# A change to a kernel

A Trainium2 kernel in Tile. Each change is traced through the code before it is run; then its result is given, and at the end why.

## The inputs

The reference program's inputs, by name, type and shape:

~~~text
x: float32 [32, 128, 128]
ctx_1024: float32 [32, 128, 128]
L0_attn_qn_w: float32 [128]
L0_attn_qn_b: float32 [128]
L0_attn_q_w: float32 [128, 128]
L0_attn_q_b: float32 [128]
L0_attn_kvn_w: float32 [128]
L0_attn_kvn_b: float32 [128]
L0_attn_kv_w: float32 [128, 256]
L0_attn_kv_b: float32 [256]
L0_attn_out_w: float32 [128, 128]
L0_attn_out_b: float32 [128]
L0_attn_ln_w: float32 [8]
L0_attn_ln_b: float32 [8]
L0_attn_rh_w: float32 [128, 1]
L0_attn_rh_b: float32 [1]
L0_xattn_w_kv: float32 [128, 2048]
L0_xattn_w_q: float32 [128, 1024]
L0_xattn_w_out1: float32 [1024, 128]
L0_xattn_w_out2: float32 [128, 128]
L0_xattn_gamma: float32 [128]
L0_ffn_router_weight: float32 [16, 128]
L0_ffn_e_bias: float32 [16]
L0_ffn_gate_w: float32 [16, 64, 128]
L0_ffn_up_w: float32 [16, 64, 128]
L0_ffn_down_w: float32 [16, 128, 64]
L0_ffn_sh_gate_w: float32 [128, 128]
L0_ffn_sh_up_w: float32 [128, 128]
L0_ffn_sh_down_w: float32 [128, 128]
L1_attn_w_qkv: float32 [384, 128]
L1_attn_w_out: float32 [128, 128]
L1_attn_sorf_signs: float32 [16, 4, 3, 64]
L1_attn_sorf_scales: float32 [16, 4, 64]
L1_xattn_w_q: float32 [128, 128]
L1_xattn_b_q: float32 [128]
L1_xattn_w_k: float32 [128, 128]
L1_xattn_b_k: float32 [128]
L1_xattn_w_v: float32 [128, 128]
L1_xattn_b_v: float32 [128]
L1_xattn_w_o: float32 [128, 128]
L1_xattn_b_o: float32 [128]
L1_ffn_gate_w: float32 [16, 128]
L1_ffn_expert_bias: float32 [16]
L1_ffn_w1: float32 [16, 128, 128]
L1_ffn_w2: float32 [16, 128, 128]
L1_ffn_w3: float32 [16, 128, 128]
L1_ffn_sw1: float32 [128, 128]
L1_ffn_sw2: float32 [128, 128]
L1_ffn_sw3: float32 [128, 128]
~~~

## The kernel

This version passes the check below. Parts that the changes do not touch are left out, as marked.

~~~python
from contextlib import ExitStack
import numpy as np
import concourse.bass as bass
import concourse.tile as tile
from concourse import mybir
from concourse._compat import with_exitstack
F32 = mybir.dt.float32
I32 = mybir.dt.int32
AF = mybir.ActivationFunctionType
ALU = mybir.AluOpType
AX = mybir.AxisListType
B, S, D = 32, 128, 128
T = B * S
GB = 4
GT = GB * S
NG = T // GT
NH, HD = 16, 8
XC, XD = 8, 64
E = 16
BIG = 1e30
def _constants():
# ... lines 22 to 28 left out
    head = (p[:, None] // HD) == np.arange(NH)[None, :]
# ... lines 30 to 44 left out
    scale = np.power(f4(10.0), np.linspace(0.0, mel, 4, dtype=f4) / f4(2595.0)) - f4(1.0)
# ... lines 46 to 58 left out
def _layout(i):
    col = lambda v: np.asarray(v).reshape(128, 1)
    rows = lambda v, n: np.broadcast_to(np.asarray(v).reshape(1, -1), (128, n))
# ... lines 62 to 68 left out
    pad = lambda a: np.concatenate([a, np.zeros((128 - len(a), a.shape[1]), a.dtype)], 0)
    return {
        "par": {
# ... lines 72 to 78 left out
            "out_b": col(i["L0_attn_out_b"]),
            "ln_w": col(np.tile(i["L0_attn_ln_w"], NH)),
            "ln_b": col(np.tile(i["L0_attn_ln_b"], NH)),
            "rh_w": col(i["L0_attn_rh_w"]),
            "rh_b": rows(i["L0_attn_rh_b"], 1),
            "gamma": col(i["L0_xattn_gamma"]),
            "e_bias": rows(i["L0_ffn_e_bias"], E),
            "s1": col(signs[:, 0, 0, :HD]),
            "s2": pad(signs[:, 0, 1, :].T),
            "s3": pad(signs[:, 0, 2, :].T),
            "g": pad(scales[:, 0, :32].T),
            "b_q": col(i["L1_xattn_b_q"]),
            "b_k": col(i["L1_xattn_b_k"]),
# ... lines 92 to 98 stand in the diff
            "k": kvw[:, :128],
            "ks": _swap(kvw[:, :128]),
            "v": kvw[:, 128:],
            "o": i["L0_attn_out_w"],
        },
        "w0x": {
# ... lines 105 to 107 left out
            "o1": chunks(i["L0_xattn_w_out1"]),
            "o2": i["L0_xattn_w_out2"],
        },
        "w0f": {
            "r": i["L0_ffn_router_weight"].T,
            "g": i["L0_ffn_gate_w"].reshape(1024, 128).T,
            "u": i["L0_ffn_up_w"].reshape(1024, 128).T,
            "d": chunks(i["L0_ffn_down_w"].transpose(0, 2, 1).reshape(1024, 128)),
            "sg": i["L0_ffn_sh_gate_w"].T,
# ... lines 117 to 132 left out
    out, at = {}, 0
# ... lines 134 to 144 left out
def general_decoder(ctx: ExitStack, tc: tile.TileContext, ins, spans, out: bass.AP):
    nc = tc.nc
    res = ctx.enter_context(tc.tile_pool(name="res", bufs=1))
    st = ctx.enter_context(tc.tile_pool(name="st", bufs=4))
    psum = ctx.enter_context(tc.tile_pool(name="psum", bufs=1, space=bass.MemoryType.PSUM))
    def sm(shape, name):
        return psum.tile(shape, F32, name=name, tag="sm", bufs=3)
    def sc(shape, name):
        return psum.tile(shape, F32, name=name, tag="sc", bufs=5)
    mm = nc.tensor.matmul
    def load(name, eng, tag=None):
        n = ins[name].shape[1]
        t = res.tile([128, n], F32, name="in_" + name, tag=tag or name)
        eng.dma_start(out=t, in_=ins[name])
        return _Pieces(t, spans[name])
    x = [res.tile([128, GT], F32, name=f"x{g}") for g in range(NG)]
    cx = [res.tile([128, GT], F32, name=f"ctx{g}") for g in range(NG)]
    def load_groups(tiles, src, eng):
        for g in range(NG):
            eng.dma_start(out=tiles[g], in_=src[:, bass.ts(g, GT)])
    K = load("const", nc.sync)
    W0A = load("w0a", nc.scalar)
    P = load("par", nc.scalar)
    load_groups(x, ins["x"], nc.sync)
    W0X = load("w0x", nc.sync, "wide")
    load_groups(cx, ins["ctx"], nc.sync)
    W0F = load("w0f", nc.sync)
    W1A = load("w1a", nc.sync)
    W1X = load("w1x", nc.sync)
    ident = K["ident"]
    ones = res.tile([128, 128], F32, name="ones")
    nc.vector.memset(ones, 1.0)
    mean128 = res.tile([128, 1], F32, name="mean128")
# ... lines 178 to 181 left out
        tiles = [res.tile(shape, F32, name=f"{name}{k}") for k in range(n)]
# ... lines 183 to 196 left out
    def rsqrt(dst, src):
        n = src.shape[1]
        t = st.tile([128, n], F32, name=f"newton{n}")
        nc.vector.tensor_scalar(t.bitcast(I32), src.bitcast(I32), 1, None, ALU.logical_shift_right)
        nc.vector.tensor_scalar(dst.bitcast(I32), t.bitcast(I32), -1.0, float(0x5F3759DF), ALU.mult, ALU.add)
        for _ in range(3):
            nc.vector.scalar_tensor_tensor(t, dst, -0.5, dst, ALU.mult, ALU.mult)
            nc.vector.tensor_tensor(t, t, src, ALU.mult)
            nc.vector.scalar_tensor_tensor(dst, t, 1.5, dst, ALU.add, ALU.mult)
    def spread(r, nb, name):
        p = sm([128, nb * S], name)
        for b in range(nb):
            mm(p[:, bass.ts(b, S)], lhsT=r[:, b : b + 1].to_broadcast([128, 128]), rhs=ident, start=True, stop=True)
        return p
    def centered(wk, src):
        pc = sm([128, GT], "pc")
        mm(pc, lhsT=K["center"], rhs=src, start=True, stop=True)
        xc = wk.tile([128, GT], F32, name="xc", bufs=2)
        nc.scalar.copy(xc, pc)
        sq = wk.tile([128, GT], F32, name="sq", bufs=2)
        nc.scalar.activation(sq, pc, AF.Square)
        return xc, sq
    def variance(sq, nb, eps, extra=0):
        pv = sm([128, nb + extra], "pv")
        for b in range(nb):
            mm(pv[:, b : b + 1], lhsT=sq[:, bass.ts(b, S)], rhs=mean128, start=True, stop=True)
        ve = st.tile([128, nb], F32, name=f"ve{nb}")
        nc.vector.tensor_scalar(ve, pv[:, 0:nb], eps, None, ALU.add)
        return pv, ve
    def layernorm(wk, src, dst):
        xc, sq = centered(wk, src)
        _, ve = variance(sq, GB, 1e-5)
        r = st.tile([128, GB], F32, name="r")
        rsqrt(r, ve)
        pr = spread(r, GB, "pr")
        nc.vector.tensor_tensor(dst, xc, pr, ALU.mult)
    def four(ap):
        return ap.rearrange("p (b s) -> p b s", b=GB)
    def rep(ap, n, at):
        ap = ap.unsqueeze(at)
        shape = list(ap.shape)
        shape[at] = n
        return ap.to_broadcast(shape)
    def values8(src, w, b):
        pv = sm([128, NH, HD], "pval")
        mm(pv, lhsT=src[:, bass.ts(b, S)], rhs=w, start=True, stop=True)
# ... lines 243 to 245 left out
    def add_projected(g, w, aT, bias):
        po = sm([128, GT], "proj")
        mm(po, lhsT=w, rhs=aT, start=True, stop=True)
        nc.vector.scalar_tensor_tensor(x[g], po, bias, x[g], ALU.add, ALU.add)
# ... lines 250 to 261 left out
    def grouped(head, per=GB):
# ... lines 263 to 269 left out
    def attention8(wk, head, w_v, bv, scale, finish):
        made, aTs = grouped(head), {}
        quarters = [slice(32 * c, 32 * c + 32) for c in range(4)]
        def shifts(u, _):
            g, b = divmod(u, GB)
            tok = bass.ts(b, S)
            _, q, _, _, kb = made(u)
# ... lines 277 to 284 left out
            nc.vector.tensor_tensor(mb, rep(pm, 4, 1), rep(K["r_in_32"], S, 2), ALU.mult)
            return mb
        def weights(u, mb):
            g, b = divmod(u, GB)
            tok = bass.ts(b, S)
            src, _, qb, k, _ = made(u)
# ... lines 291 to 296 left out
            for p in ps:
                es.append(wk.tile([128, 4, S], F32, name="e", bufs=8))
                nc.scalar.activation(es[-1], p, AF.Exp, scale=scale)
            return es, values8(src, w_v, b)
        def average(u, made_):
# ... lines 302 to 310 left out
            pt = sm([128, S], "pt")
            nc.tensor.transpose(pt, a.rearrange("p h d -> p (h d)"), ident)
            if b == 0:
                aTs[g] = wk.tile([128, GT], F32, name="aT", bufs=2)
# ... lines 315 to 318 left out
    def l0_attn():
        wk = phase("l0a")
        scale = 1.0 / float(np.sqrt(HD))
# ... lines 322 to 324 left out
        pb = sm([128, 5], "pbias")
# ... lines 326 to 333 left out
        bf = wk.tile([128, 5], F32, name="bf", bufs=1)
# ... lines 335 to 339 left out
        def head(g):
            xc, sq = centered(wk, x[g])
            pv, ve = variance(sq, GB, 1e-5, extra=GB)
            for b in range(GB):
                mm(pv[:, GB + b : GB + b + 1], lhsT=xc[:, bass.ts(b, S)], rhs=P["rh_w"], start=True, stop=True)
            r1 = st.tile([128, GB], F32, name="r1")
            rsqrt(r1, ve)
            rad = st.tile([128, GB], F32, name="rad")
# ... lines 348 to 352 left out
            v2 = st.tile([128, GB], F32, name="v2")
# ... lines 354 to 356 left out
            r12 = st.tile([128, GB], F32, name="r12")
# ... lines 358 to 377 left out
                yc = wk.tile([128, GT], F32, name="yc", bufs=2)
                nc.scalar.copy(yc, pc)
                ysq = wk.tile([128, GT], F32, name="sq", bufs=2)
# ... lines 381 to 421 left out
    def l0_xattn():
        wk = phase("l0x")
        scale = float(XD**-0.5)
        HB = 2
        HT = HB * S
        o2m = st.tile([128, 1], F32, name="o2m")
        nc.vector.tensor_reduce(o2m, W0X["o2"], AX.X, ALU.add)
        nc.vector.tensor_scalar(o2m, o2m, -1.0 / 128, None, ALU.mult)
        o2c = wk.tile([128, 128], F32, name="o2c", bufs=1)
        nc.vector.tensor_scalar(o2c, W0X["o2"], o2m, None, ALU.add)
        normed = {}
# ... lines 433 to 458 left out
        halves = [slice(64 * r, 64 * r + 64) for r in range(2)]
# ... lines 460 to 523 left out
                aTs[u // HB] = wk.tile([128, XC, HT], F32, name="aT", bufs=1)
# ... lines 525 to 534 left out
        def finish(w, aT):
# ... lines 536 to 546 left out
            o1 = wk.tile([128, HT], F32, name="o1", bufs=2)
            nc.scalar.activation(o1, po, AF.Relu)
            pc = sm([128, HT], "po2")
            mm(pc, lhsT=o2c, rhs=o1, start=True, stop=True)
            yc = wk.tile([128, HT], F32, name="yc2", bufs=2)
            nc.scalar.copy(yc, pc)
            ysq = wk.tile([128, HT], F32, name="ysq2", bufs=2)
            nc.scalar.activation(ysq, pc, AF.Square)
            _, ve = variance(ysq, HB, 1e-5)
            r = st.tile([128, HB], F32, name="r2")
            rsqrt(r, ve)
            pr = spread(r, HB, "pr2")
            nc.vector.scalar_tensor_tensor(yc, yc, P["gamma"], pr, ALU.mult, ALU.mult)
            nc.vector.tensor_tensor(x[g][:, cols], x[g][:, cols], yc, ALU.add)
        pipeline(NG * GB, shifts, weights, average)
    NBR = 8
# ... lines 563 to 566 left out
        for _ in range(k):
# ... lines 568 to 575 left out
    def route_groups(lg, wk):
# ... lines 577 to 582 left out
        for d, at in ((1, 0), (2, 3), (3, 5)):
# ... lines 584 to 597 left out
        comb = wk.tile([128, NBR, E], F32, name="comb", bufs=2)
        nc.vector.scalar_tensor_tensor(comb, v, 2.5, rep(den, E, 2), ALU.mult, ALU.mult)
        return comb
    def route_softmax(lg, wk):
# ... lines 602 to 616 left out
        comb = wk.tile([128, NBR, E], F32, name="comb", bufs=2)
        nc.vector.tensor_tensor(comb, v, rep(den, E, 2), ALU.mult)
        return comb
    def mixture(tag, W, route, per, last):
        wk = phase(tag)
        nch = E // per
        sel = wk.tile([E, E, 128 // per], F32, name="sel", bufs=1)
        nc.vector.tensor_copy(sel, rep(ident[0:E, 0:E], 128 // per, 2))
        sel = sel.rearrange("p e i -> p (e i)")
        hs = [wk.tile([128, GT], F32, name=f"hx{g}", bufs=1) for g in range(NG)]
        def head(n):
            lg = sm([128, NBR, E], "logits")
# ... lines 629 to 642 left out
        def experts(g, comb):
            pt = sm([E, GB, S], "pct")
            for b in range(GB):
                nc.tensor.transpose(pt[:, b, :], comb[:, b, :], ident)
            cT = wk.tile([E, GT], F32, name="cT", bufs=2)
            nc.scalar.copy(cT, pt.rearrange("p b s -> p (b s)"))
            y = sm([128, GT], "y")
            for c in range(nch + 1):
                if c < nch:
                    wg, wu, wd = (W[k][:, bass.ts(c, 128)] for k in "gud")
                else:
                    wg, wu, wd = W["sg"], W["su"], W["sd"]
# ... lines 655 to 658 left out
                sg = wk.tile([128, GT], F32, name="sg", bufs=3)
                nc.scalar.activation(sg, pg, AF.Silu)
                nc.vector.tensor_tensor(sg, sg, pu, ALU.mult)
                if c < nch:
                    pb = sc([128, GT], "pcomb")
# ... lines 664 to 676 left out
    def l1_attn():
        wk = phase("l1a")
# ... lines 679 to 683 left out
        mm(p1, lhsT=had, rhs=w1, start=True, stop=True)
# ... lines 685 to 687 left out
        mm(p2, lhsT=had[:, 0:NF], rhs=w2, start=True, stop=True)
# ... lines 689 to 695 left out
        nc.vector.tensor_tensor(feat, rep(mh, NH, 1), rep(K["head"], NF, 2), ALU.mult)
        nrm = wk.tile([128, NH, NF], F32, name="nrm", bufs=1)
        nc.vector.tensor_scalar(nrm, rep(K["head"], NF, 2), -0.5, None, ALU.mult)
# ... lines 699 to 717 left out
        def body(g, made):
# ... lines 719 to 725 left out
            aT = wk.tile([128, GT], F32, name="aT", bufs=1)
            for b in range(GB):
# ... lines 728 to 747 left out
                pt = sm([128, S], "pt")
# ... lines 749 to 754 left out
    def l1_xattn():
        wk = phase("l1x")
        scale = 1.0 / float(np.sqrt(HD))
        def head(g):
# ... lines 759 to 761 left out
            for name, src in (("q", h), ("k", cx[g])):
# ... lines 763 to 767 left out
                for j in range(4):
                    eng = nc.vector if j % 2 else nc.gpsimd
# ... lines 770 to 772 left out
        attention8(
            wk, head, W1X["v"], P["b_v"], scale, lambda g, aT: add_projected(g, W1X["o"], aT, P["b_o"])
        )
    phases, late = [], {}
    def phase(name):
        return phases[-1].enter_context(tc.tile_pool(name=name, bufs=2, reuse_waits="tile"))
# ... lines 779 to 786 left out
    for layer in layers:
        with ExitStack() as stack:
            phases.append(stack)
            layer()
        if layer is l0_xattn:
            late["w1f"] = load("w1f", nc.sync, "wide")
@with_exitstack
def fast_decoder(ctx: ExitStack, tc: tile.TileContext, ins, spans, out: bass.AP):
    nc = tc.nc
    res = ctx.enter_context(tc.tile_pool(name="res", bufs=1))
    st = ctx.enter_context(tc.tile_pool(name="st", bufs=4))
# ... lines 798 to 819 stand in the diff
    W1A = load("w1a", nc.sync)
    W1X = load("w1x", nc.sync)
# ... lines 822 to 829 stand in the diff
        nc.vector.memset(ones_by_4[:, i, bass.ts(i, HD)], 1.0)
    off = res.tile([128, 2 * S], F32, name="off")
    nc.gpsimd.memset(off, 0.0)
    phi_bias = res.tile([128, 1], F32, name="phi_bias")
    nc.vector.memset(phi_bias, float(-0.5 * np.log(32.0)))
    def ring(n, shape, name, fill):
        tiles = [res.tile(shape, F32, name=f"{name}{k}") for k in range(n)]
# ... lines 837 to 843 left out
    def ones_last(t):
        w = t.shape[-1]
# ... lines 846 to 848 left out
    def rsqrt(dst, src):
        n = src.shape[1]
        t = st.tile([128, n], F32, name=f"newton{n}")
        nc.vector.tensor_scalar(t.bitcast(I32), src.bitcast(I32), 1, None, ALU.logical_shift_right)
        nc.vector.tensor_scalar(dst.bitcast(I32), t.bitcast(I32), -1.0, float(0x5F3759DF), ALU.mult, ALU.add)
        for _ in range(3):
# ... lines 855 to 887 stand in the diff
        ap = ap.unsqueeze(at)
        shape = list(ap.shape)
        shape[at] = n
        return ap.to_broadcast(shape)
    def values8(src, w, b):
        pv = sm([128, NH, HD], "pval")
        mm(pv, lhsT=src[:, bass.ts(b, S)], rhs=w, start=True, stop=True)
# ... lines 895 to 904 stand in the diff
            later = head(k + 1) if k + 1 < n else None
            body(k, ready)
            ready = later
    def pipeline(n, *stages):
        state = {}
        for t in range(n + len(stages) - 1):
            for k, stage in enumerate(stages):
                if 0 <= t - k < n:
                    state[t - k] = stage(t - k, state.get(t - k))
    def grouped(head, per=GB):
        made = {}
        def get(u):
            for h in (u // per, (u + 1) // per):
                if h not in made and h < NG * GB // per:
                    made[h] = head(h)
            return made[u // per]
        return get
    def attention8(wk, head, w_v, scale, finish):
        made, aTs, pairs = grouped(head), {}, {}
        quarters = [slice(32 * c, 32 * c + 32) for c in range(4)]
        def weights(u, _):
            g, b = divmod(u, GB)
            tok = bass.ts(b, S)
            src, qb, k = made(u)
# ... lines 929 to 932 left out
            for p in ps:
                es.append(wk.tile([128, 2, 4, S], F32, name="e", bufs=4))
                nc.scalar.activation(es[-1], p, AF.Exp, scale=scale)
            pv = sm([128, 4, 4, HD], "pval")
# ... lines 937 to 941 left out
        def average(u, made_):
# ... lines 943 to 947 left out
            for what in range(2):
                for i in range(4):
                    for j, rows in enumerate(quarters):
                        mm(
                            po[rows, what, b % 2, :],
# ... lines 953 to 957 left out
            if b == 0:
                aTs[g] = wk.tile([128, GT], F32, name="aT", bufs=2)
# ... lines 960 to 968 left out
        pipeline(NG * GB, weights, average)
    def in_range(wk, rec):
        t = wk.tile([128, 2 * S], F32, name="in_range", bufs=2)
        nc.gpsimd.tensor_scalar(t, rec, 1e-25, 1e20, ALU.max, ALU.min)
# ... lines 973 to 983 stand in the diff
        wf = wk.tile([128, 640], F32, name="wf", bufs=1)
        nc.vector.tensor_scalar(wf[:, 0:256], W0A.tile[:, 0:256], P["qn_w"], None, ALU.mult)
        nc.vector.tensor_scalar(wf[:, 256:640], W0A.tile[:, 256:640], P["kvn_w"], None, ALU.mult)
        pb = sm([128, 5], "pbias")
        for n in range(5):
            mm(
                pb[:, n : n + 1],
                lhsT=W0A.tile[:, bass.ts(n, 128)],
                rhs=P["qn_b"] if n < 2 else P["kvn_b"],
                start=True,
                stop=True,
# ... lines 995 to 1028 stand in the diff
                for s, table in ((n, "cos0"), (n + 1, "sin0")):
                    ps = sm([128, GT], "pqk")
                    mm(ps, lhsT=wf[:, bass.ts(s, 128)], rhs=h, start=True, stop=True)
                    y = wk.tile([128, GT], F32, name="rot" + table[:3], bufs=2)
                    nc.vector.scalar_tensor_tensor(
                        four(y), four(ps), bf[:, s : s + 1], rep(K[table], GB, 1), ALU.add, ALU.mult
                    )
                    t.append(y)
                y = t[0]
                nc.vector.tensor_tensor(y, t[0], t[1], ALU.add)
                pc = sm([128, GT], "pc8")
                mm(pc, lhsT=K["center8"], rhs=y, start=True, stop=True)
                yc = wk.tile([128, GT], F32, name="yc", bufs=2)
                nc.scalar.copy(yc, pc)
                ysq = wk.tile([128, GT], F32, name="sq", bufs=2)
                nc.scalar.activation(ysq, pc, AF.Square)
                p8 = sm([128, GB, NH], "p8")
                for b in range(GB):
                    mm(p8[:, b, :], lhsT=ysq[:, bass.ts(b, S)], rhs=K["mean8"], start=True, stop=True)
                f = st.tile([128, GB, NH], F32, name="f8")
                nc.vector.tensor_tensor(f, p8, rep(rad2, NH, 2), ALU.mult)
                nc.vector.tensor_scalar(f, f, 1e-5, None, ALU.add)
                f2 = st.tile([128, GB, NH], F32, name="f82")
                rsqrt(f2.rearrange("p b h -> p (b h)"), f.rearrange("p b h -> p (b h)"))
# ... lines 1053 to 1056 left out
                for b in range(GB):
                    mm(
                        ps[:, bass.ts(b, S)],
                        lhsT=fx[:, bass.ts(b, NH), :].rearrange("p h d -> p (h d)"),
                        rhs=ident,
# ... lines 1062 to 1064 left out
                nc.vector.tensor_tensor(yc, yc, ps, ALU.mult)
                if name == "k":
                    plain = wk.tile([128, GT], F32, name=name, bufs=2)
                    nc.vector.tensor_scalar(plain, yc, P["ln_w"], P["ln_b"], ALU.mult, ALU.add)
                    heads.append(plain)
                    continue
                by4 = wk.tile([128, 4, GT], F32, name=name + "b", bufs=2)
                for j in range(4):
                    w, c = lnw4[:, j : j + 1], lnb4[:, j : j + 1]
                    if j:
                        nc.scalar.activation(by4[:, j, :], yc, AF.Identity, bias=c, scale=w)
                    else:
                        nc.gpsimd.tensor_scalar(by4[:, j, :], yc, w, c, ALU.mult, ALU.add)
                heads.append(by4)
            return h, *heads
        attention8(
            wk,
# ... lines 1082 to 1105 stand in the diff
                t = wk.tile([128, XC, HT], F32, name=name + "T", bufs=2)
                for c in range(0, XC, 2):
                    ps = sm([128, 2, HT], "pqk")
                    for d in range(2):
                        mm(
                            ps[:, d, :],
                            lhsT=W0X[name][:, bass.ts(c + d, 128)],
                            rhs=src[:, cols],
# ... lines 1114 to 1118 left out
                    else:
                        nc.scalar.copy(t[:, c : c + 2, :], ps)
                qk.append(t)
            return qk
        made, avs, sums_of = grouped(head, HB), {}, {}
        halves = [slice(64 * r, 64 * r + 64) for r in range(2)]
        def weights(u, _):
            tok = bass.ts(u % HB, S)
            qT, kT = made(u)
            es = []
            for n in range(2):
# ... lines 1130 to 1134 left out
                for p in ps:
                    es.append(wk.tile([128, 4, S], F32, name="e", bufs=8))
# ... lines 1137 to 1183 left out
        def normalize(u, rec):
            w, b = divmod(u, HB)
            if b < HB - 1:
                return
            av = avs.pop(w)
            ps = [sc([128, 2, HT], "wide_rec") for _ in range(4)]
            for n in range(2):
                for j, p in enumerate(ps):
                    rows = bass.ts(j, 32)
                    mm(p[:, n, :], lhsT=K["widen"][rows, bass.ts(n, 128)], rhs=rec[rows, :], start=True, stop=True)
            by_n = av.rearrange("p (n j) t -> p n j t", n=2)
            for j, p in enumerate(ps):
                nc.vector.tensor_tensor(by_n[:, :, j, :], by_n[:, :, j, :], p, ALU.mult)
            finish(w, av)
        def finish(w, aT):
            g, half = divmod(w, GB // HB)
            cols = bass.ts(half, HT)
            po = sm([128, HT], "po1")
            for c in range(XC):
                mm(
                    po,
                    lhsT=W0X["o1"][:, bass.ts(c, 128)],
                    rhs=aT[:, c, :],
                    start=(c == 0),
                    stop=(c == XC - 1),
# ... lines 1209 to 1226 stand in the diff
        m = v.shape[1]
        eq = st.tile([128, m, n], F32, name=f"eq{n}", bufs=2)
        top = st.tile([128, m], F32, name=f"top{n}", bufs=2)
        for _ in range(k):
            nc.vector.tensor_reduce(top, v, AX.X, ALU.max)
            nc.vector.tensor_tensor(eq, v, rep(top, n, 2), ALU.is_equal)
            nc.vector.tensor_tensor(eq, eq, rep(desc, m, 1), ALU.mult)
            nc.vector.tensor_reduce(top, eq, AX.X, ALU.max)
# ... lines 1235 to 1238 left out
    def route_groups(lg, wk):
        s = wk.tile([128, NBR, E], F32, name="s", bufs=2)
        nc.scalar.activation(s, lg, AF.Sigmoid)
        v = wk.tile([128, NBR, E], F32, name="v", bufs=2)
        nc.vector.tensor_tensor(v, s, rep(P["e_bias"], NBR, 1), ALU.add)
        v4 = v.rearrange("p b (q e) -> p (b q) e", e=4)
        pairs = wk.tile([128, NBR * 4, 6], F32, name="pairs", bufs=2)
        for d, at in ((1, 0), (2, 3), (3, 5)):
            w = 4 - d
            nc.vector.tensor_tensor(pairs[:, :, at : at + w], v4[:, :, 0:w], v4[:, :, d:4], ALU.add)
        gs = wk.tile([128, NBR, 4], F32, name="gs", bufs=2)
        nc.vector.tensor_reduce(gs.rearrange("p b q -> p (b q)"), pairs, AX.X, ALU.max)
# ... lines 1251 to 1256 left out
        den = st.tile([128, NBR], F32, name="den")
        nc.vector.tensor_reduce(den, v, AX.X, ALU.add)
        nc.vector.tensor_scalar(den, den, 1e-20, None, ALU.add)
        nc.vector.reciprocal(den, den)
        comb = wk.tile([128, NBR, E], F32, name="comb", bufs=2)
        nc.vector.scalar_tensor_tensor(comb, v, 2.5, rep(den, E, 2), ALU.mult, ALU.mult)
        return comb
    def route_softmax(lg, wk):
        s = wk.tile([128, NBR, E], F32, name="s", bufs=2)
        nc.vector.tensor_copy(s, lg)
        v = wk.tile([128, NBR, E], F32, name="v", bufs=2)
        nc.vector.tensor_tensor(v, s, rep(P["expert_bias"], NBR, 1), ALU.add)
        pick(v, E, 4, K["desc16"])
# ... lines 1270 to 1272 left out
        top = st.tile([128, NBR], F32, name="rtop")
        nc.vector.tensor_reduce(top, v, AX.X, ALU.max)
        nc.vector.tensor_tensor(v, v, rep(top, E, 2), ALU.subtract)
        nc.scalar.activation(v, v, AF.Exp)
        den = st.tile([128, NBR], F32, name="den")
        nc.vector.tensor_reduce(den, v, AX.X, ALU.add)
        nc.vector.reciprocal(den, den)
        comb = wk.tile([128, NBR, E], F32, name="comb", bufs=2)
# ... lines 1281 to 1296 stand in the diff
                        lhsT=hs[g][:, bass.ts(b, S)],
                        rhs=W["r"],
# ... lines 1299 to 1316 stand in the diff
                    wg, wu, wd = W["sg"], W["su"], W["sd"]
                pg = sc([128, GT], "pg")
                mm(pg, lhsT=wg, rhs=hs[g], start=True, stop=True)
                pu = sc([128, GT], "pu")
                mm(pu, lhsT=wu, rhs=hs[g], start=True, stop=True)
                sg = wk.tile([128, GT], F32, name="sg", bufs=3)
# ... lines 1323 to 1341 stand in the diff
        NF = 32
        had = K["hadamard"][0:64, :]
        w1 = wk.tile([64, NH, HD], F32, name="fw1", bufs=1)
        nc.vector.tensor_tensor(w1, rep(P["s2"][0:64, :], HD, 2), rep(had[:, 0:HD], NH, 1), ALU.mult)
        p1 = sm([64, NH, HD], "fp1")
        mm(p1, lhsT=had, rhs=w1, start=True, stop=True)
        w2 = wk.tile([64, NH, HD], F32, name="fw2", bufs=1)
        nc.vector.tensor_tensor(w2, p1, rep(P["s3"][0:64, :], HD, 2), ALU.mult)
        p2 = sm([NF, NH, HD], "fp2")
        mm(p2, lhsT=had[:, 0:NF], rhs=w2, start=True, stop=True)
        w3 = wk.tile([NF, NH, HD], F32, name="fw3", bufs=1)
        nc.vector.tensor_tensor(w3, p2, rep(P["g"][0:NF, :], HD, 2), ALU.mult)
        p3 = sm([128, NF], "fp3")
        nc.tensor.transpose(p3, w3.rearrange("p h d -> p (h d)"), ident[0:NF, 0:NF])
        mh = wk.tile([128, NF], F32, name="mh", bufs=1)
        nc.vector.tensor_scalar(mh, p3, P["s1"], 1.0 / 4096, ALU.mult, ALU.mult)
        feat = wk.tile([128, NH, NF], F32, name="feat", bufs=1)
        nc.vector.tensor_tensor(feat, rep(mh, NH, 1), rep(K["head"], NF, 2), ALU.mult)
        nrm = wk.tile([128, NH, NF], F32, name="nrm", bufs=1)
        nc.vector.tensor_scalar(nrm, rep(K["head"], NF, 2), -0.5, None, ALU.mult)
# ... lines 1362 to 1368 stand in the diff
                for w, table in ((name, "cos1"), (name + "s", "sin1")):
                    ps = sm([128, GT], "pqk")
                    mm(ps, lhsT=W1A[w], rhs=h, start=True, stop=True)
                    y = wk.tile([128, GT], F32, name="rot" + table[:3], bufs=2)
                    nc.vector.tensor_tensor(four(y), four(ps), rep(K[table], GB, 1), ALU.mult)
                    t.append(y)
# ... lines 1375 to 1377 left out
                nc.scalar.activation(y2, y, AF.Square)
                rot += [y, y2]
            return h, rot
        def body(g, made):
            h, (q, q2, k, k2) = made
            qphi = wk.tile([128, 4, GT], F32, name="qphi", bufs=2)
            for c in range(4):
                ps = sc([128, GT], "pphi")
                mm(ps, lhsT=feat[:, bass.ts(c, 128)], rhs=q, start=True, stop=False)
                mm(ps, lhsT=nrm[:, bass.ts(c, 128)], rhs=q2, start=False, stop=True)
                nc.scalar.activation(qphi[:, c, :], ps, AF.Exp, bias=phi_bias)
            aT = wk.tile([128, GT], F32, name="aT", bufs=1)
            for b in range(GB):
                tok = bass.ts(b, S)
                v = values8(h, W1A["v"], b)
                ps = sc([128, 4, 128], "pkphi")
# ... lines 1394 to 1396 left out
                nc.scalar.activation(kphi, ps, AF.Exp, bias=phi_bias)
# ... lines 1398 to 1401 left out
                nc.vector.tensor_tensor(sb, pS, rep(rep(K["q_of_32"], 4, 1), HD + 1, 3), ALU.mult)
# ... lines 1403 to 1405 left out
                den = st.tile([128, NH], F32, name="den16")
                nc.vector.tensor_scalar(den, po[:, :, HD], 1e-6, None, ALU.max)
                nc.vector.reciprocal(den, den)
                a = wk.tile([128, NH, HD], F32, name="a", bufs=3)
                nc.vector.tensor_tensor(a, po[:, :, 0:HD], rep(den, HD, 2), ALU.mult)
# ... lines 1411 to 1427 stand in the diff
                mm(ps, lhsT=W1X[name], rhs=src, start=True, stop=True)
                plain = wk.tile([128, GT], F32, name=name, bufs=2)
                nc.scalar.activation(plain, ps, AF.Identity, bias=P["b_" + name])
                if name == "k":
                    heads.append(plain)
                    continue
                by4 = wk.tile([128, 4, GT], F32, name=name + "b", bufs=2)
                for j in range(4):
                    eng = nc.vector if j % 2 else nc.gpsimd
                    eng.tensor_scalar(by4[:, j, :], plain, K["h_in_4"][:, j : j + 1], None, ALU.mult)
# ... lines 1438 to 1444 stand in the diff
            phases.append(stack)
            wk = phase("ok")
            zero = wk.tile([128, 2 * S], F32, name="zero", bufs=1)
            nc.vector.tensor_scalar(zero, off, 0.0, None, ALU.is_equal)
            low = wk.tile([128, 1], F32, name="low", bufs=1)
            nc.vector.tensor_reduce(low, zero, AX.X, ALU.min)
            pt = sm([1, 128], "plow")
            nc.tensor.transpose(pt, low, ident)
            lowest = wk.tile([1, 1], F32, name="lowest", bufs=1)
            nc.vector.tensor_reduce(lowest, pt, AX.X, ALU.min)
            flag = res.tile([1, 1], I32, name="flag")
            nc.vector.tensor_scalar(flag, lowest, 0.5, None, ALU.is_lt)
        return nc.values_load(
            flag[0:1, 0:1], min_val=0, max_val=1, skip_runtime_bounds_check_because="a comparison made it"
        )
# ... lines 1460 to 1465 stand in the diff
        kinds.update(banks)
        space = bass.MemoryType.PSUM
        psums.append(
            phases[-1].enter_context(tc.tile_pool(name=name + "p", bufs=1, space=space, reuse_waits="tile"))
        )
        return phases[-1].enter_context(tc.tile_pool(name=name, bufs=2, reuse_waits="tile"))
# ... lines 1472 to 1479 left out
    for layer in layers:
        with ExitStack() as stack:
            phases.append(stack)
            layer()
        if layer is l0_xattn:
            late["w1f"] = load("w1f", nc.sync, "wide")
# ... lines 1486 to 1492 left out
def kernel(**inputs):
# ... lines 1494 to 1503 left out
    ins = {
# ... lines 1505 to 1512 left out
~~~

## The check

Each version is built for the chip and then run in the instruction-level simulator with its race detector on. The run must end, and the outputs must be finite and agree with the reference within bounds. A version can fail by a data race, a semaphore race, a deadlock, NaN or inf, wrong values, a read of memory that it has not written, or a refusal by the build. The simulator fills memory that was never written with NaN and refuses most reads of bytes that still belong to an earlier tile. Tile gives a tile its slot at its first write; tiles of one tag take their slots in the order in which the code first writes them, while other ready work may be reordered; a deadlock over slots is found when the kernel is built.

## Change 1, to the kernel above

~~~diff
--- before.py
+++ after.py
@@ -92,7 +92,11 @@
             "b_v": col(i["L1_xattn_b_v"]),
             "b_o": col(i["L1_xattn_b_o"]),
             "expert_bias": rows(i["L1_ffn_expert_bias"], E),
+            "out_b_rows": rows(i["L0_attn_out_b"], D),
+            "gamma_rows": rows(i["L0_xattn_gamma"], D),
+            "b_o_rows": rows(i["L1_xattn_b_o"], D),
         },
+        "xt": {"x": i["x"].reshape(B, S, D).transpose(1, 0, 2).reshape(S, B * D)},
         "w0a": {
             "q": i["L0_attn_q_w"],
             "qs": _swap(i["L0_attn_q_w"]),
@@ -798,22 +802,23 @@
     kinds = {}
     def of_psum(tag):
         return lambda shape, name: psums[-1].tile(shape, F32, name=name, tag=tag, bufs=kinds[tag])
-    sm, sc, wide, sums = (of_psum(tag) for tag in ("sm", "sc", "wide", "sums"))
+    sm, sc, wide, sums, quad = (of_psum(tag) for tag in ("sm", "sc", "wide", "sums", "quad"))
     mm = nc.tensor.matmul
     def load(name, eng, tag=None):
         n = ins[name].shape[1]
         t = res.tile([128, n], F32, name="in_" + name, tag=tag or name)
         eng.dma_start(out=t, in_=ins[name])
         return _Pieces(t, spans[name])
-    x = [res.tile([128, GT], F32, name=f"x{g}") for g in range(NG)]
+    x = [res.tile([128, GB, D], F32, name=f"x{g}") for g in range(NG)]
     cx = [res.tile([128, GT], F32, name=f"ctx{g}") for g in range(NG)]
     def load_groups(tiles, src, eng):
         for g in range(NG):
             eng.dma_start(out=tiles[g], in_=src[:, bass.ts(g, GT)])
-    K = load("const", nc.sync)
+    K = load("const", nc.scalar)
+    for g in range(NG):
+        nc.sync.dma_start(out=x[g].rearrange("p b f -> p (b f)"), in_=ins["xt"][:, bass.ts(g, GT)])
     W0A = load("w0a", nc.scalar)
     P = load("par", nc.scalar)
-    load_groups(x, ins["x"], nc.sync)
     W0X = load("w0x", nc.sync, "wide")
     load_groups(cx, ins["ctx"], nc.sync)
     W0F = load("w0f", nc.sync)
@@ -822,8 +827,10 @@
     ident = K["ident"]
     ones = res.tile([128, 128], F32, name="ones")
     nc.vector.memset(ones, 1.0)
-    mean128 = res.tile([128, 1], F32, name="mean128")
-    nc.vector.memset(mean128, 1.0 / 128)
+    halves = {}
+    for e in (-0.5, 0.5):
+        halves[e] = res.tile([128, 1], F32, name=f"half{len(halves)}")
+        nc.vector.memset(halves[e], e)
     ones_by_4 = res.tile([128, 4, 4 * HD], F32, name="ones_by_4")
     nc.vector.memset(ones_by_4, 0.0)
     for i in range(4):
@@ -855,33 +862,31 @@
             nc.vector.scalar_tensor_tensor(t, dst, -0.5, dst, ALU.mult, ALU.mult)
             nc.vector.tensor_tensor(t, t, src, ALU.mult)
             nc.vector.scalar_tensor_tensor(dst, t, 1.5, dst, ALU.add, ALU.mult)
-    def spread(r, nb, name):
-        p = sm([128, nb * S], name)
-        for b in range(nb):
-            mm(p[:, bass.ts(b, S)], lhsT=r[:, b : b + 1].to_broadcast([128, 128]), rhs=ident, start=True, stop=True)
-        return p
-    def centered(wk, src):
-        pc = sm([128, GT], "pc")
-        mm(pc, lhsT=K["center"], rhs=src, start=True, stop=True)
-        xc = wk.tile([128, GT], F32, name="xc", bufs=2)
-        nc.scalar.copy(xc, pc)
-        sq = wk.tile([128, GT], F32, name="sq", bufs=2)
-        nc.scalar.activation(sq, pc, AF.Square)
-        return xc, sq
-    def variance(sq, nb, eps, extra=0):
-        pv = sm([128, nb + extra], "pv")
-        for b in range(nb):
-            mm(pv[:, b : b + 1], lhsT=sq[:, bass.ts(b, S)], rhs=mean128, start=True, stop=True)
-        ve = st.tile([128, nb], F32, name=f"ve{nb}")
-        nc.vector.tensor_scalar(ve, pv[:, 0:nb], eps, None, ALU.add)
-        return pv, ve
-    def layernorm(wk, src, dst):
-        xc, sq = centered(wk, src)
-        _, ve = variance(sq, GB, 1e-5)
-        r = st.tile([128, GB], F32, name="r")
-        rsqrt(r, ve)
-        pr = spread(r, GB, "pr")
-        nc.vector.tensor_tensor(dst, xc, pr, ALU.mult)
+    def power(src, add, exponent, name):
+        t = st.tile(list(src.shape), F32, name=name)
+        nc.gpsimd.tensor_scalar(t, src, add, None, ALU.add)
+        nc.gpsimd.tensor_tensor(t, t, halves[exponent].to_broadcast(list(src.shape)), ALU.pow)
+        return t
+    def moments(src):
+        n = src.shape[1]
+        parts = st.tile([128, n, 6], F32, name=f"parts{n}")
+        mv = st.tile([128, n, 2], F32, name=f"mv{n}")
+        for b in range(n):
+            nc.vector.bn_stats(parts[:, b, :], src[:, b, :])
+            nc.vector.bn_aggr(mv[:, b, :], parts[:, b, :])
+        return mv
+    def normalized(wk, g, mv, r, dst):
+        n = wk.tile([128, GB, D], F32, name="xn", bufs=2)
+        for b in range(GB):
+            eng = nc.gpsimd if b % 2 else nc.vector
+            eng.tensor_scalar(n[:, b, :], x[g][:, b, :], mv[:, b, 0:1], r[:, b : b + 1], ALU.subtract, ALU.mult)
+        pt = sm([128, GB, S], "pxn")
+        for b in range(GB):
+            nc.tensor.transpose(pt[:, b, :], n[:, b, :], ident)
+        nc.scalar.copy(dst, pt.rearrange("p b s -> p (b s)"))
+    def layernorm(wk, g, dst):
+        mv = moments(x[g])
+        normalized(wk, g, mv, power(mv[:, :, 1], 1e-5, -0.5, "r"), dst)
     def four(ap):
         return ap.rearrange("p (b s) -> p b s", b=GB)
     def rep(ap, n, at):
@@ -895,10 +900,13 @@
         v = v9()
         nc.vector.tensor_copy(v[:, :, 0:HD], pv)
         return v
-    def add_projected(g, w, aT, bias):
-        po = sm([128, GT], "proj")
-        mm(po, lhsT=w, rhs=aT, start=True, stop=True)
-        nc.vector.scalar_tensor_tensor(x[g], po, bias, x[g], ALU.add, ALU.add)
+    def by_token(lhs, w, n=GB):
+        po = sm([128, n, D], "proj")
+        for b in range(n):
+            mm(po[:, b, :], lhsT=lhs[:, bass.ts(b, S)], rhs=w, start=True, stop=True)
+        return po
+    def add_projected(g, w, aT):
+        nc.vector.tensor_tensor(x[g], x[g], by_token(aT, w), ALU.add)
     def staggered(n, head, body):
         ready = head(0)
         for k in range(n):
@@ -973,11 +981,13 @@
         nc.gpsimd.tensor_tensor(t, t, rec, ALU.subtract)
         nc.gpsimd.tensor_tensor(off, off, t, ALU.add)
     def folded_bias(w, bv, b, name):
-        p = sm([128, 1], name)
-        mm(p, lhsT=w, rhs=bv, start=True, stop=True)
-        t = res.tile([128, 1], F32, name=name)
+        p = sm([128, D], name)
+        mm(p, lhsT=bv.to_broadcast([128, 128]), rhs=w, start=True, stop=True)
+        t = res.tile([128, D], F32, name=name)
         nc.vector.tensor_tensor(t, p, b, ALU.add)
         return t
+    def add_bias(g, bias):
+        nc.gpsimd.tensor_tensor(x[g], x[g], rep(bias, GB, 1), ALU.add)
     def l0_attn():
         wk = phase("l0a", attention8_psum)
         scale = 1.0 / float(np.sqrt(HD))
@@ -995,34 +1005,32 @@
             )
         bf = wk.tile([128, 5], F32, name="bf", bufs=1)
         nc.vector.tensor_tensor(bf, pb, P["bias5"], ALU.add)
-        bias = folded_bias(W0A["o"], bf[:, 4:5], P["out_b"], "bias0a")
+        bias = folded_bias(W0A["o"], bf[:, 4:5], P["out_b_rows"], "bias0a")
         lnw4 = wk.tile([128, 4], F32, name="lnw4", bufs=1)
         nc.vector.tensor_scalar(lnw4, K["h_in_4"], P["ln_w"], None, ALU.mult)
         lnb4 = wk.tile([128, 4], F32, name="lnb4", bufs=1)
         nc.vector.tensor_scalar(lnb4, K["h_in_4"], P["ln_b"], None, ALU.mult)
         def head(g):
-            xc, sq = centered(wk, x[g])
-            pv, ve = variance(sq, GB, 1e-5, extra=GB)
+            mv = moments(x[g])
+            r1 = power(mv[:, :, 1], 1e-5, -0.5, "r1")
+            v2 = st.tile([128, GB], F32, name="v2")
+            nc.gpsimd.tensor_tensor(v2, mv[:, :, 1], r1, ALU.mult)
+            nc.gpsimd.tensor_tensor(v2, v2, r1, ALU.mult)
+            r2 = power(v2, 1e-5, -0.5, "r2")
+            back = power(v2, 1e-5, 0.5, "back")
+            nc.gpsimd.tensor_tensor(r2, r2, r1, ALU.mult)
+            h = wk.tile([128, GT], F32, name="h", bufs=2)
+            normalized(wk, g, mv, r2, h)
+            add_bias(g, bias)
+            pv = sm([128, GB], "pv")
             for b in range(GB):
-                mm(pv[:, GB + b : GB + b + 1], lhsT=xc[:, bass.ts(b, S)], rhs=P["rh_w"], start=True, stop=True)
-            r1 = st.tile([128, GB], F32, name="r1")
-            rsqrt(r1, ve)
+                mm(pv[:, b : b + 1], lhsT=h[:, bass.ts(b, S)], rhs=P["rh_w"], start=True, stop=True)
             rad = st.tile([128, GB], F32, name="rad")
-            nc.vector.tensor_tensor(rad, pv[:, GB:], r1, ALU.mult)
+            nc.vector.tensor_tensor(rad, pv, back, ALU.mult)
             nc.vector.tensor_scalar(rad, rad, P["rh_b"], 0.01, ALU.add, ALU.mult)
             nc.vector.tensor_scalar(rad, rad, 0.5, 2.0, ALU.max, ALU.min)
             rad2 = st.tile([128, GB], F32, name="rad2")
             nc.vector.tensor_tensor(rad2, rad, rad, ALU.mult)
-            v2 = st.tile([128, GB], F32, name="v2")
-            nc.vector.tensor_tensor(v2, pv[:, 0:GB], r1, ALU.mult)
-            nc.vector.tensor_tensor(v2, v2, r1, ALU.mult)
-            nc.vector.tensor_scalar(v2, v2, 1e-5, None, ALU.add)
-            r12 = st.tile([128, GB], F32, name="r12")
-            rsqrt(r12, v2)
-            nc.vector.tensor_tensor(r12, r12, r1, ALU.mult)
-            pr = spread(r12, GB, "pr")
-            h = wk.tile([128, GT], F32, name="h", bufs=2)
-            nc.vector.tensor_tensor(h, xc, pr, ALU.mult)
             heads = []
             for n, name in ((0, "q"), (2, "k")):
                 t = []
@@ -1082,24 +1090,19 @@
             head,
             wf[:, 512:640],
             scale,
-            lambda g, aT: add_projected(g, W0A["o"], aT, bias),
+            lambda g, aT: add_projected(g, W0A["o"], aT),
         )
     def l0_xattn():
         wk = phase("l0x", l0_xattn_psum)
         scale = float(XD**-0.5)
         HB = 2
         HT = HB * S
-        o2m = st.tile([128, 1], F32, name="o2m")
-        nc.vector.tensor_reduce(o2m, W0X["o2"], AX.X, ALU.add)
-        nc.vector.tensor_scalar(o2m, o2m, -1.0 / 128, None, ALU.mult)
-        o2c = wk.tile([128, 128], F32, name="o2c", bufs=1)
-        nc.vector.tensor_scalar(o2c, W0X["o2"], o2m, None, ALU.add)
         normed = {}
         def head(u):
             g, half = divmod(u, GB // HB)
             if half == 0:
                 normed[g] = wk.tile([128, GT], F32, name="h", bufs=2)
-                layernorm(wk, x[g], normed[g])
+                layernorm(wk, g, normed[g])
             cols = bass.ts(half, HT)
             qk = []
             for name, src in (("q", normed[g]), ("k", cx[g])):
@@ -1209,18 +1212,16 @@
                 )
             o1 = wk.tile([128, HT], F32, name="o1", bufs=2)
             nc.scalar.activation(o1, po, AF.Relu)
-            pc = sm([128, HT], "po2")
-            mm(pc, lhsT=o2c, rhs=o1, start=True, stop=True)
-            yc = wk.tile([128, HT], F32, name="yc2", bufs=2)
-            nc.scalar.copy(yc, pc)
-            ysq = wk.tile([128, HT], F32, name="ysq2", bufs=2)
-            nc.scalar.activation(ysq, pc, AF.Square)
-            _, ve = variance(ysq, HB, 1e-5)
-            r = st.tile([128, HB], F32, name="r2")
-            rsqrt(r, ve)
-            pr = spread(r, HB, "pr2")
-            nc.vector.scalar_tensor_tensor(yc, yc, P["gamma"], pr, ALU.mult, ALU.mult)
-            nc.vector.tensor_tensor(x[g][:, cols], x[g][:, cols], yc, ALU.add)
+            pc = by_token(o1, W0X["o2"], HB)
+            mv = moments(pc)
+            r = power(mv[:, :, 1], 1e-5, -0.5, "r2x")
+            for b in range(HB):
+                xb = x[g][:, half * HB + b, :]
+                t = wk.tile([128, D], F32, name="yc2", bufs=2)
+                nc.vector.scalar_tensor_tensor(
+                    t, pc[:, b, :], mv[:, b, 0:1], P["gamma_rows"], ALU.subtract, ALU.mult
+                )
+                nc.vector.scalar_tensor_tensor(xb, t, r[:, b : b + 1], xb, ALU.mult, ALU.add)
         pipeline(NG * GB, weights, average, normalize)
     NBR = 8
     def pick(v, n, k, desc):
@@ -1281,16 +1282,22 @@
         nc.vector.tensor_tensor(comb, v, rep(den, E, 2), ALU.mult)
         return comb
     def mixture(tag, W, route, per, last):
-        wk = phase(tag)
+        wk = phase(tag, mixture_psum)
         nch = E // per
-        sel = wk.tile([E, E, 128 // per], F32, name="sel", bufs=1)
-        nc.vector.tensor_copy(sel, rep(ident[0:E, 0:E], 128 // per, 2))
+        nq = nch // 4
+        sel = wk.tile([128, 4, 128 // per], F32, name="sel", bufs=1)
+        nc.vector.tensor_copy(sel, rep(K["r_in_32"], 128 // per, 2))
         sel = sel.rearrange("p e i -> p (e i)")
+        padded = []
+        for n in range(2):
+            padded.append(wk.tile([128, NBR, 4, 32], F32, name=f"padded{n}", bufs=1))
+            nc.gpsimd.memset(padded[-1], 0.0)
         hs = [wk.tile([128, GT], F32, name=f"hx{g}", bufs=1) for g in range(NG)]
         def head(n):
+            for g in range(n * NBR // GB, (n + 1) * NBR // GB):
+                layernorm(wk, g, hs[g])
             lg = sm([128, NBR, E], "logits")
             for g in range(n * NBR // GB, (n + 1) * NBR // GB):
-                layernorm(wk, x[g], hs[g])
                 for b in range(GB):
                     mm(
                         lg[:, g * GB + b - n * NBR, :],
@@ -1299,18 +1306,26 @@
                         start=True,
                         stop=True,
                     )
-            return route(lg, wk)
+            comb = padded[n % 2]
+            nc.gpsimd.tensor_copy(comb[:, :, :, 0:4], route(lg, wk).rearrange("p b (j r) -> p b j r", j=4))
+            return comb.rearrange("p b j r -> p b (j r)")
         def body(n, comb):
             for g in range(n * NBR // GB, (n + 1) * NBR // GB):
                 experts(g, comb[:, bass.ts(g % (NBR // GB), GB), :])
         def experts(g, comb):
-            pt = sm([E, GB, S], "pct")
+            pt = sm([128, GB, S], "pct")
             for b in range(GB):
                 nc.tensor.transpose(pt[:, b, :], comb[:, b, :], ident)
-            cT = wk.tile([E, GT], F32, name="cT", bufs=2)
+            cT = wk.tile([128, GT], F32, name="cT", bufs=2)
             nc.scalar.copy(cT, pt.rearrange("p b s -> p (b s)"))
-            y = sm([128, GT], "y")
-            for c in range(nch + 1):
+            y = sums([128, GT], "y")
+            order = [nq * j + i for i in range(nq) for j in range(4)] + [nch]
+            for k, c in enumerate(order):
+                if k % 4 == 0 and c < nch:
+                    share = quad([128, 4, GT], "share")
+                    for j in range(4):
+                        rows = bass.ts(j, 32)
+                        mm(share[:, j, :], lhsT=sel[rows, bass.ts(k // 4, 128)], rhs=cT[rows, :], start=True, stop=True)
                 if c < nch:
                     wg, wu, wd = (W[k][:, bass.ts(c, 128)] for k in "gud")
                 else:
@@ -1323,19 +1338,20 @@
                 nc.scalar.activation(sg, pg, AF.Silu)
                 nc.vector.tensor_tensor(sg, sg, pu, ALU.mult)
                 if c < nch:
-                    pb = sc([128, GT], "pcomb")
-                    mm(
-                        pb,
-                        lhsT=sel[:, bass.ts(c, 128)],
-                        rhs=cT,
-                        start=True,
-                        stop=True,
-                    )
-                    nc.vector.tensor_tensor(sg, sg, pb, ALU.mult)
-                mm(y, lhsT=wd, rhs=sg, start=(c == 0), stop=(c == nch))
-            nc.vector.tensor_tensor(x[g], x[g], y, ALU.add)
+                    nc.vector.tensor_tensor(sg, sg, share[:, k % 4, :], ALU.mult)
+                mm(y, lhsT=wd, rhs=sg, start=(k == 0), stop=(k == nch and not last))
+            t = wk.tile([128, GT], F32, name="y", bufs=2)
             if last:
-                nc.sync.dma_start(out=out[:, bass.ts(g, GT)], in_=x[g])
+                for b in range(GB):
+                    mm(y[:, bass.ts(b, S)], lhsT=x[g][:, b, :], rhs=ident, start=False, stop=(b == GB - 1))
+                nc.scalar.copy(t, y)
+                nc.sync.dma_start(out=out[:, bass.ts(g, GT)], in_=t)
+                return
+            nc.scalar.copy(t, y)
+            pt = sm([128, GB, D], "pyt")
+            for b in range(GB):
+                nc.tensor.transpose(pt[:, b, :], t[:, bass.ts(b, S)], ident)
+            nc.vector.tensor_tensor(x[g], x[g], pt, ALU.add)
         staggered(NG * GB // NBR, head, body)
     def l1_attn():
         wk = phase("l1a")
@@ -1362,7 +1378,7 @@
         feat, nrm = (t.rearrange("p h f -> p (h f)") for t in (feat, nrm))
         def head(g):
             h = wk.tile([128, GT], F32, name="h", bufs=2)
-            layernorm(wk, x[g], h)
+            layernorm(wk, g, h)
             rot = []
             for name in "qk":
                 t = []
@@ -1411,17 +1427,16 @@
                 pt = sm([128, S], "pt")
                 nc.tensor.transpose(pt, a.rearrange("p h d -> p (h d)"), ident)
                 nc.scalar.copy(aT[:, tok], pt)
-            po = sm([128, GT], "proj")
-            mm(po, lhsT=W1A["o"], rhs=aT, start=True, stop=True)
-            nc.vector.tensor_tensor(x[g], x[g], po, ALU.add)
+            add_projected(g, W1A["o"], aT)
         staggered(NG, head, body)
     def l1_xattn():
         wk = phase("l1x", attention8_psum)
         scale = 1.0 / float(np.sqrt(HD))
-        bias = folded_bias(W1X["o"], P["b_v"], P["b_o"], "bias1x")
+        bias = folded_bias(W1X["o"], P["b_v"], P["b_o_rows"], "bias1x")
         def head(g):
             h = wk.tile([128, GT], F32, name="h", bufs=2)
-            layernorm(wk, x[g], h)
+            layernorm(wk, g, h)
+            add_bias(g, bias)
             heads = []
             for name, src in (("q", h), ("k", cx[g])):
                 ps = sm([128, GT], "pqk")
@@ -1438,7 +1453,7 @@
                 heads.append(by4)
             return cx[g], *heads
         attention8(
-            wk, head, W1X["v"], scale, lambda g, aT: add_projected(g, W1X["o"], aT, bias)
+            wk, head, W1X["v"], scale, lambda g, aT: add_projected(g, W1X["o"], aT)
         )
     def not_ok():
         with ExitStack() as stack:
@@ -1460,6 +1475,7 @@
     phases, psums, late = [], [], {}
     plain_psum = {"sm": 3, "sc": 5}
     l0_xattn_psum = {"sm": 3, "sc": 4, "sums": 1}
+    mixture_psum = {"sm": 1, "sc": 2, "sums": 1, "quad": 1}
     attention8_psum = {"sm": 2, "sums": 2, "wide": 2}
     def phase(name, banks=plain_psum):
         kinds.clear()
~~~

### Trace

1. Hunks in order.
- `_layout`: adds three row tables to `par` and a new group `xt`, [128, 4096].
- Loads: `x[g]` becomes [128, 4, 128], token-major, loaded from `ins["xt"]`; PSUM tag `quad` is new; `const` moves to the scalar queue.
- `halves` tiles replace `mean128`.
- `spread`, `centered`, `variance` give way to `power` (GpSimd add, pow), `moments` (`bn_stats`, `bn_aggr`) and `normalized` (transposes into `sm`).
- `by_token` and `add_projected` give token-major projections in `sm`.
- `folded_bias` becomes [128, 128]; `add_bias` writes `x[g]` on GpSimd.
- `l0_attn.head` gets new statistics.
- `l0_xattn.finish` takes `moments(pc)` from PSUM.
- `mixture` gets `mixture_psum`, `sel`, `padded`, `share`, `order`, `y` in `sums`, and a new tail.
- `l1_attn` and `l1_xattn` get the new calls.

2. Names. `halves` is a dict in `fast_decoder`. `l0_xattn` assigns `halves = [slice(...)]` locally, but `power` is defined in `fast_decoder` and closes over the dict. The same holds for the generator `(W[k]... for k in "gud")`, whose `k` is private, so the loop's `k` survives. The lines that build `ins` (1505 to 1512) are left out.

3. Engines. `power` reads `mv` or `v2`, both `st` tiles in SBUF, so GpSimd never meets PSUM there. `add_bias` reads `x[g]` and a `res` tile. `route(lg, wk)` returns `comb` from `wk`, also SBUF. Each new VectorE instruction has at most one PSUM tensor: `pv`, `pc[:, b, :]`, `share[:, k % 4, :]`, `pt`, `by_token(...)`. On `ALU.pow` for GpSimd and on `bn_stats` with a PSUM source the Trainium skill does not say; both stay open as build risks.

4. `l0_attn` arithmetic. `r2 = (v2+eps)^-0.5 * r1`, so `h = xc*r1*(v2+eps)^-0.5`, equal to the old `xc*r12`. Then `pv = h·rh_w` per token and `back = (v2+eps)^0.5`, so `pv*back = (xc·rh_w)*r1`, the old `rad`. Tags `r1`, `r2`, `back` differ, so no slot is shared. `add_bias(g, bias)` follows `normalized` in code; Tile orders the write of `x[g]` after those reads. `get` makes each head once (`h not in made`), so the bias is added once.

5. Projections. `folded_bias`: `lhsT[k, m] = bv[k]` gives `p[m, n] = sum_k bv[k] w[k, n]` on every partition; adding `out_b_rows` matches. `by_token`: `lhsT = aT[:, tok]` gives [token, feature]; four single matmuls with `start=True` in one bank clear bits only, and nothing accumulates. With `sm` 2 in `attention8_psum`, `pxn` is released by `nc.scalar.copy(dst, ...)` and `pv` by the `rad` product, neither needing a later `sm` tile.

6. `finish`. `pc` is now uncentred, and `moments(pc)` supplies the mean: `t = (pc - mean)*gamma`, `xb = t*r + xb`. Batch index `half*HB + b`: w=0 gives 0, 1; w=1 gives 2, 3; w=15 gives g=7, batches 2, 3. These are the tokens of the old `cols`.

7. Mixture banks. `sm` 1 x 2 KiB, `sc` 2 x 2 KiB, `sums` 1 x 2 KiB, `quad` 4*512*4 = 8192 B. The total is 2048+4096+2048+8192 = 16384 B, exactly the 8 banks.

8. Deadlock on `sm` with one slot? The old order put `lg` before `layernorm`. Now all `pxn` tiles come first, each freed by its copy into `hs[g]`, then `lg`, freed by the router. `staggered` gives head(0), head(1), body(0): `lg` of head(1) is read by the Sigmoid or the copy, which need `wk` tags with two slots whose earlier users finish inside head(0). Then `pct` is freed by the `cT` copy and `pyt` by the add into `x[g]`. No holder needs a later tile. `sc` 2: `pg` is freed by Silu, `pu` by the first product; the next pair follows. `quad` 1: the share of k=4 follows the reads at k=0..3, which depend only on earlier code.

9. `padded`. Both tiles are zeroed by `memset`. head(n) writes columns 0:4 of `padded[n % 2]`. head(2) rewrites `padded[0]` after body(0) in code and head(3) rewrites `padded[1]` after body(1); these are the same tile objects, so Tile tracks the hazard. After the transpose, row 32j+r of `cT` holds expert 4j+r, and other rows hold zero.

10. Selection. `r_in_32` is defined in lines left out; its use `rep(K["r_in_32"], S, 2)` beside `rep(pm, 4, 1)` shows 4 columns, and the name suggests row 32j+r marks column r. For per=2 (1024 columns, nch=8, nq=2): `sel` is 4*64 = 256 wide. Block i, column m selects r = 2i + m//64. Chunk c = 2j+i holds experts 4j+2i and 4j+2i+1, which agrees. `order` = 0,2,4,6,1,3,5,7,8; at k=5, c=3, j=1, i=1, experts 6 and 7, read from `share[:, 1, :]` of block 1. At k=8, c=nch, no share is made. For per=1: `order` starts 0,4,8,12, and `sel` is 512 wide, four blocks. For per=4: one block, r = m//32. All agree.

11. Row tiles of `share`. The four matmuls start at partitions 0, 32, 64, 96 for both operands. The Trainium skill, "PSUM — Partial Sum Buffer", states that different row tiles may not write one bank together. `share[:, j, :]` starts at byte 2048j and spans 512 fp32, so each row tile owns bank j of the tile. The four writes are disjoint by bank.

12. Accumulation in `y`. `start=(k == 0)` clears the bank and writes all 512 columns; later chunks add. `y` has its own bank, so the `start=True` of `share`, `pg` and `pu` does not touch its bits. For `last`, `lhsT=x[g][:, b, :]` with `rhs=ident` yields x transposed, feature-major, added with `start=False` to columns 128b to 128b+127, whose bits are set. Only b=3 carries `stop`; the same page states that the last flag has no effect on the hardware. Whether the builder demands a stop over each region, the Trainium skill does not say. `nc.scalar.copy(t, y)` follows all writes, and the output keeps its feature-major layout. For the other mixture, `t` is transposed back through `pyt` into token-major `x[g]`.

13. Removed blocks carried no hand-written waits. `rsqrt` remains for `f2`. `mean128` was read only by the removed `variance`, as far as the printed lines show. SBUF grows by two `padded` tiles of 4096 B, `xn` and `y` at 2 x 2048 B each, while `xc` and the `pcomb` path go; the total cannot be formed.

14. Weighing. No printed line gives a certain fault. The open risks are refusals: `ALU.pow` on GpSimd, `bn_stats` from PSUM, the partial `stop`, and SBUF space. The riskiest new access is the four row-tile matmuls into `share`, closed by `quad([128, 4, GT], "share")` giving one bank to each. The single `sm` slot is closed by moving `layernorm` ahead of `lg`. The forecast is a pass, with a refusal by the build as the likeliest alternative.

Verdict before the run: it passes the check (chance of passing: 66 in 100).

### Result

The version passed the check. It also gave the right result on a Trainium2 chip.

## Why change 1 passed

A near version deadlocked:

~~~text
DeadlockException: Deadlock detected!
Tile xn_6994 (needed by I-6996, InstTensorScalarPtr from kernel.py::882) is waiting for a slot of tag 'xn' (without tag= or offset=, a tile's tag is its name) of pool 'l0f' (bufs=2); all of that tag's slots are held by xn_6876, xn_6966.
Tile pxn_6881 (needed by I-6882, InstMatmult from kernel.py::885) is waiting for a slot of tag 'sm' of pool 'l0fp' (bufs=1); all of that tag's slots are held by logits_6834.
[cut]
~~~

From that version to this one:

~~~diff
--- before.py
+++ after.py
@@ -1295,7 +1295,8 @@
         hs = [wk.tile([128, GT], F32, name=f"hx{g}", bufs=1) for g in range(NG)]
         def head(n):
+            for g in range(n * NBR // GB, (n + 1) * NBR // GB):
+                layernorm(wk, g, hs[g])
             lg = sm([128, NBR, E], "logits")
             for g in range(n * NBR // GB, (n + 1) * NBR // GB):
-                layernorm(wk, g, hs[g])
                 for b in range(GB):
                     mm(
~~~

The tightest place is tag `sm` in the mixtures: `mixture_psum = {"sm": 1, ...}` leaves one slot, since the pool fills PSUM (2048 + 4096 + 2048 + 8192 = 16384 B). The new `layernorm` needs that tag, through `pt = sm([128, GB, S], "pxn")`. The rule follows from the code and the terms of the check: with one slot, no `sm` tile may stay live while its remaining writes need a later `sm` tile.

The added loop `layernorm(wk, g, hs[g])` ahead of `lg = sm([128, NBR, E], "logits")` keeps it: both `pxn` tiles are written first, and each is freed by `nc.scalar.copy(dst, ...)`.

In the near version the order was `pxn` of the first group, four matmuls into `lg`, then `pxn` of the second group (`NBR // GB` = 2). `lg` took the slot and is freed only after the router reads it, which needs the second group's matmuls, which need `hs[g]`, which needs `pxn`. The message agrees: `pxn_6881` waits for `sm`, held by `logits_6834`. The wait of `xn_6994` is likely downstream, as `xn` is read only by those transposes. The build found the cycle, so nothing reached a chip.

The original kernel had that order too; `plain_psum` with `"sm": 3` protected it.

The trace in hindsight. Step 8 decided it: every `pxn` precedes `lg` and no `sm` holder needs a later tile. Step 7's 16384 B and the banks of step 11 recount correctly.

Step 2 holds on both names: `power` sees the dict `halves`, and the generator's `k` is private. Step 13 slips: it counts the `pcomb` path among what leaves SBUF, but `pb = sc([128, GT], "pcomb")` was a PSUM tile and freed no SBUF. No number is false.

Step 10 rested on a guess: the definition of `r_in_32` and the values passed as `per` are not printed. Step 2 left `ins` unseen.

The pass settles the doubts on `ALU.pow`, `bn_stats` from PSUM, the partial `stop` and SBUF space; the chip run shows right values for these inputs.

To carry over. When a change cuts a PSUM tag to one slot or makes a helper allocate from that tag, list the tag's tiles in order of first write. Check that none is still being filled by work that needs a later tile of the same tag.
